# A change to a kernel

A Trainium2 kernel in raw Bass. Each change is traced through the code before it is run; then its result is given, and at the end why.

## The inputs

From the reference program:

~~~python
kernel_name = 'mk_early_fusion_d1_tok_img512_r4_073b1d'
~~~

The reference program's inputs, by name, type and shape:

~~~text
x: float32 [16, 3, 176, 208]
txt: float32 [16, 128, 128]
L0_tok_W: float32 [128, 768]
L0_tok_b: float32 [128]
L0_tok_cls_token: float32 [1, 1, 128]
L0_tok_pos_emb: float32 [1, 144, 1]
L0_attn_in_w: float32 [512, 128]
L0_attn_in_b: float32 [512]
L0_attn_conv_w: float32 [256, 1, 4]
L0_attn_conv_b: float32 [256]
L0_attn_xp_w: float32 [288, 256]
L0_attn_xp_b: float32 [288]
L0_attn_dt_w: float32 [256, 256]
L0_attn_dt_b: float32 [256]
L0_attn_A_log: float32 [256, 16]
L0_attn_D_skip: float32 [256]
L0_attn_out_w: float32 [128, 256]
L0_attn_out_b: float32 [128]
L0_attn_ln_g: float32 [128]
L0_attn_ln_b: float32 [128]
L0_ffn_Wr: float32 [128, 8]
L0_ffn_W1: float32 [8, 128, 512]
L0_ffn_b1: float32 [8, 512]
L0_ffn_W2: float32 [8, 512, 128]
L0_ffn_b2: float32 [8, 128]
~~~

## The kernel

This version passes the check below. Parts that the changes do not touch are left out, as marked.

~~~python
from contextlib import ExitStack
import concourse.bass as bass
from concourse import mybir
ALU = mybir.AluOpType
ACT = mybir.ActivationFunctionType
AX = mybir.AxisListType
F32 = mybir.dt.float32
BF16 = mybir.dt.bfloat16
I32 = mybir.dt.int32
P = 128
B = 16
NPATCH = 143
TI = NPATCH + 1
T = TI + 128
KT = 6
NH = 2
NS = 16
KC = 4
E = 8
FT = 4
CAP = 1024
CHUNK = 512
LOG_FLOOR = -13.815510557964274
# ... lines 24 to 30 stand in the diff
def each_batch(eng, body):
    body(0, 0, True)
    body(1, 1, True)
    with eng.Fori(1, B // 2) as i:
        for s in range(2):
            body(i * 2 + s, s, False)
def skewed(eng, head, tail):
    head(0, 0, True)
    head(1, 1, True)
    tail(0, 0, True)
    head(2, 0, False)
    tail(1, 1, True)
    with eng.Fori(1, B // 2 - 1) as i:
        for s in range(2):
            head(i * 2 + s + 1, 1 - s, False)
            tail(i * 2 + s, s, False)
    head(B - 1, 1, False)
    tail(B - 2, 0, False)
    tail(B - 1, 1, False)
def nothing(*_):
    pass
def build_program(nc, patches, txt, tokw, tok_rows, tok_cols, vecs, inw, convw, xpw, xpb, dtw, alog, outw, wr,
                  w1, w2, ident_c, sel_c, group_c, below_c, mean_c, bits_i, bits_f, out):
    h_save = nc.dram_tensor("h_save", [P, B, T], F32, kind="Internal").ap()
    with ExitStack() as ctx:
        def sb(name, shape, dt=F32):
            return ctx.enter_context(nc.sbuf_tensor(name, shape, dt))
        def sem(name):
            return ctx.enter_context(nc.semaphore(name))
        bank = [ctx.enter_context(nc.psum_tensor(f"bank{i}", [P, 512], F32)) for i in range(8)]
        WORK = 10952
        work = sb("work", [P, WORK])
        xn = sb("xn", [P, B, T])
        xs = sb("xs", [P, B, NH, T])
        dt = sb("dt", [P, B, NH, T])
        dtx = sb("dtx", [P, B, NH, T])
        bc = sb("bc", [96, B, T], BF16)
        vec = sb("vec", [P, NV])
        hvec = sb("hvec", [P, NV])
        ident = sb("ident", [P, P])
# ... lines 71 to 77 stand in the diff
        dtw_s = sb("dtw_s", [P, NH, NH * P])
        outw_s = sb("outw_s", [P, NH, P])
        convw_s = sb("convw_s", [P, NH * KC])
        negA = sb("negA", [P, NH, NS])
        wr_s = sb("wr_s", [P, E])
        def view(arr, off, *shape, rows=P, dtype=F32):
            size = 1
            for d in shape:
                size *= d
            v = arr[0:rows, off:off + (size if dtype != BF16 else size // 2)]
            if dtype != F32:
                v = v.bitcast(dtype)
            names = "abcd"[:len(shape)]
            return v if len(shape) == 1 else v.rearrange(
                f"p ({' '.join(names)}) -> p {' '.join(names)}", **dict(zip(names, shape)))
        hT = view(work, 0, B, T)
        oT = dt[:, :, :, :].rearrange("p b h t -> p (b h t)")[:, 0:B * T].rearrange("p (b t) -> p b t", b=B)
        class Scratch:
            def __init__(self, off=B * T):
                self.off = off
            def take(self, *shape, **kw):
                size = 1
                for d in shape:
                    size *= d
                v = view(work, self.off, *shape, **kw)
                self.off += size if kw.get("dtype") != BF16 else size // 2
                assert self.off <= WORK, self.off
                return v
            def two(self, *shape, **kw):
                return [self.take(*shape, **kw) for _ in range(2)]
        def row(arr, b):
            return arr[:, bass.ds(b, 1), :].rearrange("p o t -> p (o t)")
        def both(arr, b):
            return arr[:, bass.ds(b, 1), :, :].rearrange("p o h t -> p (o h) t")
        stage_done = [sem(f"stage{k}_done") for k in range(9)]
        def fence(eng, k):
            eng.drain().then_inc(stage_done[k], 1)
            eng.wait_ge(stage_done[k], 4)
        passed = sem("passed")
        def apart(eng):
            eng.sem_inc(passed, 1)
        block = ctx.enter_context(nc.Block())
        consts_in, late_in, text_in, tok_mm, tok_ev = (
            sem(n) for n in ("consts_in", "late_in", "text_in", "tok_mm", "tok_ev"))
        pat_in = [sem(f"pat_in{s}") for s in range(2)]
        m = Scratch()
        pat = m.two(KT, TI)
        tokw_s = m.take(KT, P)
        tokr_s = m.take(P, rows=3)
        tokc_s = m.take(TI, rows=3)
        EARLY = [(vec[:, :], vecs), (tokw_s, tokw), (tokr_s, tok_rows), (tokc_s, tok_cols), (meanm[:, :], mean_c)]
        LATE = [(ident[:, :], ident_c), (inw_s[:, :], inw), (convw_s[:, :], convw), (xpw_s[:, :, :], xpw),
                (xpb_s[:, :], xpb), (dtw_s[:, :, :], dtw), (negA[:, :, :], alog), (outw_s[:, :, :], outw),
                (wr_s[:, :], wr), (sel[:, :, :], sel_c)]
        def tok_sync(sp):
            for dst, src in EARLY:
                sp.dma_start(dst, src).then_inc(consts_in, 16)
            def load(b, s, first):
                if not first:
                    sp.wait_ge(tok_mm, b - 1)
                sp.dma_start(pat[s], patches[bass.ds(b, 1)].rearrange("o p k n -> (o p) k n")).then_inc(pat_in[s], 16)
            each_batch(sp, load)
        def tok_pool(pool):
            pool.dma_start(hT[:, :, TI:T], txt).then_inc(text_in, 16)
            for dst, src in LATE:
                pool.dma_start(dst, src).then_inc(late_in, 16)
        def tok_pe(pe):
            pe.wait_ge(consts_in, 16 * len(EARLY))
            def tok(b, s, first):
# ... lines 147 to 150 left out
                for k in range(KT):
                    mm = nc.tensor.matmul(bank[s][:, 0:TI], tokw_s[:, k, :], pat[s][:, k, :], start=False,
                                          stop=(k == KT - 1))
                mm.then_inc(tok_mm, 1)
            each_batch(pe, tok)
        def tok_act(act):
            def evict(b, s, first):
                act.wait_ge(tok_mm, b + 1)
                nc.scalar.copy(row(hT, b)[:, 0:TI], bank[s][:, 0:TI]).then_inc(tok_ev, 1)
# ... lines 160 to 163 left out
        class LayerNorm:
            def __init__(self, name, src, dst):
                self.src, self.dst = src, dst
                self.mean, self.cent, self.sq, self.var, self.log, self.rstd, self.out = (
                    sem(f"{name}_{n}") for n in ("mean", "cent", "sq", "var", "log", "rstd", "out"))
            def pe(self, pe):
                def mean(b, s, first):
                    if not first:
                        pe.wait_ge(self.cent, b - 1)
                    nc.tensor.matmul(bank[s][:, 0:T], meanm[:, :], row(self.src, b), start=True,
# ... lines 174 to 181 left out
            def act(self, act):
# ... lines 183 to 188 left out
                def rstd(b, s, first):
                    act.wait_ge(self.var, b + 1)
                    nc.scalar.activation(ln_log[s], bank[2 + s][:, 0:T], ACT.Ln,
                                         bias=vec[:, V_EPS:V_EPS + 1]).then_inc(self.log, 1)
# ... lines 193 to 195 left out
                    nc.scalar.activation(ln_rs[s], ln_log[s], ACT.Exp, scale=-0.5).then_inc(self.rstd, 1)
                skewed(act, square, rstd)
            def dve(self, dve, finish=None):
                def center(b, s, first):
                    dve.wait_ge(self.mean, b + 1)
                    nc.vector.tensor_tensor(row(self.dst, b), row(self.src, b), bank[s][:, 0:T],
                                            ALU.subtract).then_inc(self.cent, 1)
                def scale(b, s, first):
                    dve.wait_ge(self.rstd, b + 1)
                    nc.vector.tensor_tensor(row(self.dst, b), row(self.dst, b), ln_rs[s],
                                            ALU.mult).then_inc(self.out, 1)
                    if finish:
                        finish(b, s, first)
                skewed(dve, center, scale)
        ln_in = LayerNorm("ln_in", hT, xn)
        in_mm, in_ev, conv_mm, conv_th, conv_half, conv_out = (
            sem(n) for n in ("in_mm", "in_ev", "conv_mm", "conv_th", "conv_half", "conv_out"))
        negA_exp, setup_ok, h_saved = sem("negA_exp"), sem("setup_ok"), sem("h_saved")
        m = Scratch()
        xpad, cth, chalf = m.two(NH, T + KC - 1), m.two(NH, T), m.two(NH, T)
        def conv_setup_dve(dve):
            dve.wait_ge(late_in, 16 * len(LATE))
            dve.wait_ge(consts_in, 16 * len(EARLY))
            for h in range(NH):
# ... lines 220 to 232 stand in the diff
                if not first:
                    pe.wait_ge(in_ev, b - 1)
                for h in range(NH):
                    mm = nc.tensor.matmul(bank[4 * s + h][:, 0:T], inw_s[:, h * P:(h + 1) * P], row(xn, b),
                                          start=True, stop=True)
                mm.then_inc(in_mm, 1)
            def conv(b, s, first):
                pe.wait_ge(in_ev, b + 1)
                if not first:
                    pe.wait_ge(conv_half, b - 1)
                for h in range(NH):
                    for k in range(KC):
                        mm = nc.tensor.matmul(bank[4 * s + 2 + h][:, 0:T], diag[:, h, k, :],
                                              xpad[s][:, h, k:k + T], start=(k == 0), stop=(k == KC - 1))
                mm.then_inc(conv_mm, 1)
            skewed(pe, inproj, conv)
        def conv_act(act):
            act.wait_ge(late_in, 16 * len(LATE))
            nc.scalar.activation(negA[:, :, :], negA[:, :, :], ACT.Exp).then_inc(negA_exp, 1)
            act.wait_ge(setup_ok, SETUP)
            def evict(b, s, first):
                act.wait_ge(in_mm, b + 1)
                if not first:
                    act.wait_ge(conv_mm, b - 1)
                for h in range(NH):
                    a = nc.scalar.activation(xpad[s][:, h, KC - 1:], bank[4 * s + h][:, 0:T], ACT.Identity,
                                             bias=vec[:, V_INB + h:V_INB + h + 1])
                a.then_inc(in_ev, 1)
            def gate(b, s, first):
# ... lines 262 to 264 left out
                for h in range(NH):
                    a = nc.scalar.activation(cth[s][:, h, :], bank[4 * s + 2 + h][:, 0:T], ACT.Tanh, scale=0.5,
                                             bias=hvec[:, V_CB + h:V_CB + h + 1])
                a.then_inc(conv_th, 1)
                for h in range(NH):
                    a = nc.scalar.activation(chalf[s][:, h, :], bank[4 * s + 2 + h][:, 0:T], ACT.Identity, scale=0.5,
                                             bias=hvec[:, V_CB + h:V_CB + h + 1])
                a.then_inc(conv_half, 1)
            skewed(act, evict, gate)
        def conv_dve(dve):
            def silu(b, s, first):
                dve.wait_ge(conv_th, b + 1)
                dve.wait_ge(conv_half, b + 1)
                nc.vector.scalar_tensor_tensor(both(xs, b), cth[s], 1.0, chalf[s], ALU.add,
                                               ALU.mult).then_inc(conv_out, 1)
            each_batch(dve, silu)
        (xp_mm, dtin_ev, bcf_ev, dt_mm, dt_abs, dt_exp, dt_log, dt_relu, dt_ser, dt_mask, dt_sel, dt_ok, dtx_ok,
         bc_cp, bc_sub, bz) = (sem(n) for n in (
# ... lines 283 to 286 left out
        dser, dmask = m.take(NH, T), m.take(NH, T, dtype=I32)
        bcf, bcr = m.two(T, rows=32), m.take(T, rows=32)
        bcq = m.take(T, rows=32, dtype=BF16)
        def steps_pe(pe):
            def xproj(b, s, first):
# ... lines 292 to 294 left out
                for k in range(NH):
                    nc.tensor.matmul(bank[3 * s][0:32, 0:T], xpw_s[:, k, 0:32], both(xs, b)[:, k, :],
                                     start=(k == 0), stop=(k == NH - 1))
                for h in range(NH):
                    for k in range(NH):
                        mm = nc.tensor.matmul(bank[3 * s + 1 + h][:, 0:T], xpw_s[:, k, 32 + h * P:32 + (h + 1) * P],
                                              both(xs, b)[:, k, :], start=(k == 0), stop=(k == NH - 1))
                mm.then_inc(xp_mm, 1)
            def steps(b, s, first):
# ... lines 304 to 306 left out
                for h in range(NH):
                    for k in range(NH):
                        mm = nc.tensor.matmul(bank[6 + h][:, 0:T], dtw_s[:, k, h * P:(h + 1) * P],
                                              dtin[s][:, k, :], start=(k == 0), stop=(k == NH - 1))
                mm.then_inc(dt_mm, 1)
            skewed(pe, xproj, steps)
        def steps_act(act):
            nc.scalar.preload_act_table_set("natural_log_exp_and_others")
            def evict(b, s, first):
# ... lines 316 to 318 left out
                for h in range(NH):
                    a = nc.scalar.activation(dtin[s][:, h, :], bank[3 * s + 1 + h][:, 0:T], ACT.Identity,
                                             bias=vec[:, V_DTIN + h:V_DTIN + h + 1])
# ... lines 322 to 324 left out
                nc.scalar.activation(bcf[s], bank[3 * s][0:32, 0:T], ACT.Identity, bias=xpb_s[:, :]).then_inc(bcf_ev, 1)
            def softplus(b, s, first):
# ... lines 327 to 330 left out
                for h in range(NH):
                    a = nc.scalar.activation(dexp[s][:, h, :], bank[6 + h][:, 0:T], ACT.Abs,
                                             bias=vec[:, V_DTB + h:V_DTB + h + 1])
                a.then_inc(dt_abs, 1)
                act.wait_ge(dt_abs, b + 1)
                nc.scalar.activation(dexp[s], dexp[s], ACT.Exp, scale=-1.0).then_inc(dt_exp, 1)
                act.wait_ge(dt_exp, b + 1)
                nc.scalar.activation(dlog[s], dexp[s], ACT.Ln, bias=1.0).then_inc(dt_log, 1)
            skewed(act, evict, softplus)
        def steps_dve(dve):
            def one(b, s, first):
                dve.wait_ge(dt_abs, b + 1)
                for h in range(NH):
                    a = nc.vector.tensor_scalar(drel[s][:, h, :], bank[6 + h][:, 0:T],
                                                vec[:, V_DTB + h:V_DTB + h + 1], 0.0, ALU.add, ALU.max)
                a.then_inc(dt_relu, 1)
                dve.wait_ge(dt_exp, b + 1)
                nc.vector.tensor_scalar(dser, dexp[s], 1.0 / 3, -0.5, ALU.mult, ALU.add).then_inc(dt_ser, 1)
                nc.vector.tensor_scalar(dmask, dexp[s], SERIES_BELOW, None, ALU.is_lt).then_inc(dt_mask, 1)
                dve.wait_ge(dt_ser, 3 * b + 1)
                nc.vector.tensor_tensor(dser, dser, dexp[s], ALU.mult).then_inc(dt_ser, 1)
                dve.wait_ge(dt_ser, 3 * b + 2)
                nc.vector.scalar_tensor_tensor(dser, dser, 1.0, dexp[s], ALU.add, ALU.mult).then_inc(dt_ser, 1)
# ... lines 354 to 356 left out
                apart(dve)
                nc.vector.copy_predicated(dlog[s], dmask, dser).then_inc(dt_sel, 1)
                dve.wait_ge(dt_sel, b + 1)
                nc.vector.tensor_tensor(both(dt, b), dlog[s], drel[s], ALU.add).then_inc(dt_ok, 1)
            each_batch(dve, one)
        def steps_pool(pool):
            def one(b, s, first):
                pool.wait_ge(bcf_ev, b + 1)
                apart(pool)
                nc.gpsimd.tensor_copy(row(bc, b)[0:32, :], bcf[s]).then_inc(bc_cp, 1)
                pool.wait_ge(bc_cp, 3 * b + 1)
                apart(pool)
                nc.gpsimd.tensor_tensor(bcr, bcf[s], row(bc, b)[0:32, :], ALU.subtract).then_inc(bc_sub, 1)
                pool.wait_ge(bc_sub, 2 * b + 1)
                apart(pool)
                nc.gpsimd.tensor_copy(bcq, bcr).then_inc(bc_cp, 1)
                pool.wait_ge(bc_cp, 3 * b + 2)
                apart(pool)
                nc.gpsimd.tensor_copy(row(bc, b)[32:64, :], bcq).then_inc(bc_cp, 1)
                nc.gpsimd.tensor_tensor(row(bc, b)[64:96, :], bcr, bcq, ALU.subtract).then_inc(bc_sub, 1)
                pool.wait_ge(bc_cp, 3 * b + 3)
                pool.wait_ge(bc_sub, 2 * b + 2)
                pool.wait_ge(dt_ok, b + 1)
                apart(pool)
                nc.gpsimd.tensor_tensor(both(dtx, b), both(dt, b), both(xs, b), ALU.mult).then_inc(dtx_ok, 1)
            each_batch(pool, one)
        TILE = max(NH * g * (1 + tl) for _, tl, g in RANGES)
        m = Scratch(0)
        s_mask, s_u = m.take(TILE), m.take(TILE)
# ... lines 386 to 404 stand in the diff
                return buf[:, 0:self.segs * (1 + self.tl)]
            def seg(self, buf):
                return self.flat(buf).rearrange("p (s t) -> p s t", s=self.segs)
            def body(self, buf):
                return self.seg(buf)[:, :, 1:]
            def body_bh(self, buf):
                return self.seg(buf).rearrange("p (b h) t -> p b h t", h=NH)[:, :, :, 1:]
            def array(self, arr):
                return arr[:, bass.ds(self.g * self.gb, self.gb), :, self.t0:self.t0 + self.tl]
            def rows_bc(self):
                return bc[:, bass.ds(self.g * self.gb, self.gb), self.t0:self.t0 + self.tl]
            def per_token(self, ap):
                return ap[:, 0:self.gb * self.tl].rearrange("p (b o t) -> p b o t", b=self.gb, o=1).to_broadcast(
# ... lines 418 to 453 stand in the diff
                nc.tensor.matmul(bank[x.s][:, 0:n], sel[:, bass.ds(x.n, 1), :].rearrange("p o m -> p (o m)"),
                                 x.rows_bc(), start=True, stop=True).then_inc(S["bmm"], 1)
                until(pe, "ccopy", x.k - 2)
# ... lines 457 to 531 stand in the diff
                                               ALU.mult).then_inc(S["inp"], 1)
                until(dve, "decay", x.k)
# ... lines 534 to 557 stand in the diff
        zth, zhalf = m.two(NH, T), m.two(NH, T)
        def gate_pe(pe):
            def z(b, s, first):
                if not first:
                    pe.wait_ge(z_half, b - 1)
                for h in range(NH):
                    mm = nc.tensor.matmul(bank[2 * s + h][:, 0:T], inw_s[:, (NH + h) * P:(NH + h + 1) * P],
                                          row(xn, b), start=True, stop=True)
                mm.then_inc(z_mm, 1)
            def outproj(b, s, first):
                pe.wait_ge(yz_ok, b + 1)
                if not first:
                    pe.wait_ge(o_ok, b - 1)
                for k in range(NH):
                    mm = nc.tensor.matmul(bank[4 + s][:, 0:T], outw_s[:, k, :], both(dtx, b)[:, k, :],
                                          start=(k == 0), stop=(k == NH - 1))
                mm.then_inc(o_mm, 1)
            skewed(pe, z, outproj)
        def gate_act(act):
            def one(b, s, first):
                act.wait_ge(z_mm, b + 1)
                if not first:
                    act.wait_ge(z_silu, b - 1)
                for h in range(NH):
                    a = nc.scalar.activation(zth[s][:, h, :], bank[2 * s + h][:, 0:T], ACT.Tanh, scale=0.5,
                                             bias=hvec[:, V_INB + NH + h:V_INB + NH + h + 1])
                a.then_inc(z_th, 1)
                for h in range(NH):
                    a = nc.scalar.activation(zhalf[s][:, h, :], bank[2 * s + h][:, 0:T], ACT.Identity, scale=0.5,
                                             bias=hvec[:, V_INB + NH + h:V_INB + NH + h + 1])
                a.then_inc(z_half, 1)
            each_batch(act, one)
        def gate_dve(dve):
            def silu(b, s, first):
                dve.wait_ge(z_th, b + 1)
                dve.wait_ge(z_half, b + 1)
                nc.vector.scalar_tensor_tensor(both(dtx, b), zth[s], 1.0, zhalf[s], ALU.add,
                                               ALU.mult).then_inc(z_silu, 1)
                dve.wait_ge(z_silu, b + 1)
                nc.vector.tensor_tensor(both(dtx, b), both(dtx, b), both(xs, b), ALU.mult).then_inc(yz_ok, 1)
            def residual(b, s, first):
                dve.wait_ge(o_mm, b + 1)
                nc.vector.scalar_tensor_tensor(row(oT, b), bank[4 + s][:, 0:T], vec[:, V_OUTB:V_OUTB + 1],
                                               row(xn, b), ALU.add, ALU.add).then_inc(o_ok, 1)
            skewed(dve, silu, residual)
        ln_blk = LayerNorm("ln_blk", oT, oT)
        aff_ok, h2_ok = sem("aff_ok"), sem("h2_ok")
        def block_dve(dve):
            def add(b, s, first):
                dve.wait_ge(ln_blk.out, b + 1)
                nc.vector.tensor_scalar(row(oT, b), row(oT, b), vec[:, V_LNG:V_LNG + 1], vec[:, V_LNB:V_LNB + 1],
                                        ALU.mult, ALU.add).then_inc(aff_ok, 1)
                dve.wait_ge(aff_ok, b + 1)
                nc.vector.tensor_tensor(row(hT, b), row(hT, b), row(oT, b), ALU.add).then_inc(h2_ok, 1)
            dve.wait_ge(h_back, 16)
            ln_blk.dve(dve, finish=add)
        ln_moe = LayerNorm("ln_moe", hT, xn)
        bigx = xs[:, :, :, :].rearrange("p b h t -> p (b h t)")
        bigd = dt[:, :, :, :].rearrange("p b h t -> p (b h t)")
        bigy = dtx[:, :, :, :].rearrange("p b h t -> p (b h t)")
        lg_mm, lg_ev, lg_moved, rt_in, rt_pe, rt_dve, rt_act, rt_cand, wt_moved, w_in = (
            sem(n) for n in ("lg_mm", "lg_ev", "lg_moved", "rt_in", "rt_pe", "rt_dve", "rt_act", "rt_cand", "wt_moved",
                             "w_in"))
        lg = view(bigy, 0, B, T, rows=E)
        wrow = view(bigy, 0, B * T, rows=32)
        wq = view(bigy, B * T, B * T, rows=32, dtype=BF16)
# ... lines 624 to 627 left out
        bitI, bitF = view(bigx, T * 5 + 2 * P, NBITS, dtype=I32), view(bigx, T * 5 + 2 * P + 32, NBITS)
        sm = view(bigx, T * 5 + 2 * P + 64, 32)
        smi = sm.bitcast(I32)
        rowv = view(bigx, T * 5 + 2 * P + 96, P, rows=1)
        rowe = view(bigx, T * 5 + 3 * P + 96, E, rows=1)
        rowx = view(bigx, T * 5 + 3 * P + 96 + E, P, rows=1)
# ... lines 634 to 644 left out
        def logits_act(act):
            def one(b, s, first):
                act.wait_ge(lg_mm, b + 1)
                nc.scalar.copy(row(lg, b), bank[s][0:E, 0:T]).then_inc(lg_ev, 1)
            each_batch(act, one)
        def route_sync(sp):
            sp.wait_ge(lg_ev, B)
            for e in range(E):
                sp.dma_start(lgr[e * B:(e + 1) * B, :], lg[e:e + 1, :, :]).then_inc(lg_moved, 16)
            sp.wait_ge(rt_dve, R_WEIGHTS)
            for e in range(E):
                sp.dma_start(wrow[NS + e:NS + e + 1, :].rearrange("e (b t) -> e b t", b=B),
                             pick[e * B:(e + 1) * B, :]).then_inc(wt_moved, 16)
        R_BITS = 8
        R_WEIGHTS = R_BITS + 3 * NBITS + 11
        def route_pe(pe):
            n = [0]
            def mm(out_, lhsT, rhs, ve, ac=0):
# ... lines 663 to 669 left out
            nc.tensor.transpose(bank[4][0:1, 0:P], col(C_MAX), ident[:, :]).then_inc(rt_pe, 1)
            mm(bank[5][:, 0:1], rowx[:, :], ident[0:1, 0:1], 4)
            mm(bank[6][:, 0:1], group, col(C_SUM), 5, 1)
            with pe.Fori(0, NBITS) as i:
# ... lines 674 to 676 left out
            mm(bank[4][:, 0:1], group, col(C_GT), base + 2)
            mm(bank[5][:, 0:1], below, col(C_EQ), base + 4)
        def route_act(act):
            act.wait_ge(rt_dve, 5)
            nc.scalar.activation(prob, lgr, ACT.Exp, bias=col(C_NEG), accum_out=col(C_SUM)).then_inc(rt_act, 1)
        def route_dve(dve):
# ... lines 683 to 690 left out
            did(nc.vector.tensor_reduce(col(C_MAX), lgr, AX.X, ALU.max))
            dve.wait_ge(rt_pe, 1)
            did(nc.vector.tensor_reduce(rowe, bank[4][0:1, 0:P].rearrange("p (e b) -> p e b", e=E), AX.X,
                                        ALU.max))
            did(nc.vector.tensor_copy(rowx.rearrange("p (e b) -> p e b", e=E),
                                      rowe.rearrange("p (e o) -> p e o", o=1).to_broadcast([1, E, B])))
            dve.wait_ge(rt_pe, 2)
            did(nc.vector.tensor_scalar(col(C_NEG), bank[5][:, 0:1], -1.0, None, ALU.mult))
            dve.wait_ge(rt_pe, 3)
            did(nc.vector.reciprocal(col(C_INV), bank[6][:, 0:1]))
            did(nc.vector.tensor_scalar(prob, prob, col(C_INV), None, ALU.mult))
            did(nc.vector.memset(coli(C_THR), 0))
            assert n[0] == R_BITS
            with dve.Fori(0, NBITS) as i:
                nc.vector.tensor_tensor(coli(C_CAND), coli(C_THR), bitI[:, bass.ds(i, 1)],
                                        ALU.bitwise_or).then_inc(rt_cand, 1)
                dve.wait_ge(rt_cand, i + 1)
                nc.vector.tensor_scalar(flag, prob, col(C_CAND), None, ALU.is_ge, ALU.add,
                                        accum_out=col(C_CNT)).then_inc(rt_dve, 1)
                dve.wait_ge(rt_pe, i + 4)
                nc.vector.tensor_scalar(coli(C_ADD), bank[7][:, 0:1], float(CAP), bitF[:, bass.ds(i, 1)], ALU.is_ge,
                                        ALU.mult).then_inc(rt_dve, 1)
# ... lines 713 to 717 left out
            did(nc.vector.tensor_reduce(col(C_GT), flag, AX.X, ALU.add))
            did(nc.vector.tensor_scalar(lgr, prob, col(C_THR), None, ALU.is_equal))
            did(nc.vector.tensor_reduce(col(C_EQ), lgr, AX.X, ALU.add))
            did(nc.vector.tensor_tensor_scan(pick, ones_t, lgr, 0.0, ALU.mult, ALU.add))
            dve.wait_ge(rt_pe, 3 + NBITS + 2)
            did(nc.vector.tensor_scalar(pick, pick, bank[5][:, 0:1], bank[4][:, 0:1], ALU.add, ALU.add))
            did(nc.vector.tensor_scalar(pick, pick, float(CAP), None, ALU.is_le))
            did(nc.vector.tensor_tensor(pick, pick, lgr, ALU.mult))
            did(nc.vector.tensor_tensor(pick, pick, flag, ALU.add))
            did(nc.vector.tensor_tensor(pick, pick, prob, ALU.mult))
# ... lines 728 to 739 left out
        M = {n: sem(f"moe_{n}") for n in ("hid", "gelu", "out", "wmm", "oev", "scaled", "added")}
        stored = sem("stored")
        hflat = work[:, 0:B * T]
        xflat = xn[:, :, :].rearrange("p b t -> p (b t)")
        def experts(eng, before, head, tail, after):
            def chunk(c, n):
                before(c, n)
                head(c, n, 0, 0)
                for e in range(E):
                    if e + 1 < E:
                        head(c, n, e + 1, (e + 1) % 2)
                    tail(c, n, e, e % 2)
                after(c, n)
            with eng.Fori(0, B * T // CHUNK) as c:
                chunk(c, CHUNK)
            chunk(B * T // CHUNK, B * T % CHUNK)
        def tokens(arr, c, n):
            return arr[:, bass.ds(c * CHUNK, n)]
        def moe_pe(pe):
            pe.wait_ge(w_in, 32)
            def hidden(c, n, e, s):
                k = c * E + e
                for f in range(FT):
                    pe.wait_ge(M["gelu"], k * FT + (f + 1))
                    nc.tensor.matmul(bank[f][:, 0:n], w1_s[:, bass.ds(e, 1), f * P:(f + 1) * P].rearrange(
                        "p o m -> p (o m)"), tokens(xflat, c, n), start=True, stop=True).then_inc(M["hid"], 1)
            def outputs(c, n, e, s):
                k = c * E + e
                pe.wait_ge(M["scaled"], k + 1)
                nc.tensor.matmul(bank[6 + s][:, 0:n], sel[:, bass.ds(e + NS, 1), :].rearrange("p o m -> p (o m)"),
                                 tokens(wsp, c, n), start=True, stop=True).then_inc(M["wmm"], 1)
                pe.wait_ge(M["oev"], k + 1)
                for f in range(FT):
                    pe.wait_ge(M["gelu"], k * FT + (f + 1 + FT))
                    mm = nc.tensor.matmul(bank[4 + s][:, 0:n], w2_s[:, bass.ds(e, 1), f * P:(f + 1) * P].rearrange(
                        "p o m -> p (o m)"), hid[s][:, f, 0:n], start=(f == 0), stop=(f == FT - 1))
                mm.then_inc(M["out"], 1)
            pe.sem_inc(M["out"], 2)
            experts(pe, nothing, hidden, outputs, nothing)
        def moe_act(act):
            act.sem_inc(M["gelu"], FT)
            act.sem_inc(M["oev"], 2)
            def gelu(c, n, e, s):
                k = c * E + e
                act.wait_ge(M["out"], k + 1)
                for f in range(FT):
                    act.wait_ge(M["hid"], k * FT + (f + 1))
                    nc.scalar.activation(hid[s][:, f, 0:n], bank[f][:, 0:n], ACT.Gelu,
                                         bias=vec[:, bass.ds(e * FT + (V_B1 + f), 1)]).then_inc(M["gelu"], 1)
            def evict(c, n, e, s):
                k = c * E + e
                act.wait_ge(M["out"], k + 3)
                act.wait_ge(M["added"], k + 1)
                nc.scalar.activation(part[s][:, 0:n], bank[4 + s][:, 0:n], ACT.Identity,
                                     bias=vec[:, bass.ds(e + V_B2, 1)]).then_inc(M["oev"], 1)
            experts(act, nothing, gelu, evict, nothing)
        def moe_dve(dve):
            dve.sem_inc(M["scaled"], 2)
            dve.sem_inc(M["added"], 2)
            def add(c, n, e, s):
# ... lines 800 to 802 left out
                nc.vector.tensor_tensor(part[s][:, 0:n], part[s][:, 0:n], bank[6 + s][:, 0:n],
                                        ALU.mult).then_inc(M["scaled"], 1)
                dve.wait_ge(M["scaled"], k + 3)
                dve.wait_ge(M["added"], k + 2)
                nc.vector.tensor_tensor(tokens(hflat, c, n), tokens(hflat, c, n), part[s][:, 0:n],
                                        ALU.add).then_inc(M["added"], 1)
            experts(dve, nothing, nothing, add, nothing)
        def moe_sync(sp):
            def store(c, n):
                sp.wait_ge(M["added"], c * E + (E + 2))
                sp.dma_start(out[:, bass.ds(c * CHUNK, n)], tokens(hflat, c, n)).then_inc(stored, 16)
            with sp.Fori(0, B * T // CHUNK) as c:
                store(c, CHUNK)
            store(B * T // CHUNK, B * T % CHUNK)
            sp.wait_ge(stored, 16 * (B * T // CHUNK + 1))
        @block.sync
        def _(sp):
# ... lines 820 to 825 left out
            for dst, src in ((group, group_c), (below, below_c), (bitI, bits_i), (bitF, bits_f)):
                sp.dma_start(dst, src).then_inc(rt_in, 16)
# ... lines 828 to 832 left out
        def _(pe):
# ... lines 834 to 841 left out
        def _(act):
# ... lines 843 to 851 left out
        def _(dve):
            for k, stage in enumerate((nothing, ln_in.dve, lambda e: (conv_setup_dve(e), conv_dve(e)), steps_dve,
# ... lines 854 to 860 left out
        def _(pool):
            for k, stage in enumerate((tok_pool, nothing, nothing, steps_pool, lambda e: (e.wait_ge(h_saved, 16), scan_pool(e)),
                                       nothing, nothing, nothing, nothing)):
                stage(pool)
                fence(pool, k)
def kernel(x, txt, L0_tok_W, L0_tok_b, L0_tok_cls_token, L0_tok_pos_emb, L0_attn_in_w, L0_attn_in_b, L0_attn_conv_w,
# ... lines 867 to 881 left out
    patches = np.asarray(x).reshape(B, 3, 11, 16, 13, 16).transpose(0, 3, 5, 1, 2, 4).reshape(B, KT, P, NPATCH)
# ... lines 883 to 889 left out
    for j in range(32):
        sel[:, j, j] = 0.5 if j < NS else 1
    q = np.arange(P)
    same = q[:, None] // B == q[None] // B
    bits = (1 << np.arange(NBITS - 1, -1, -1)).astype(np.int32)
    arrays = {
# ... lines 896 to 900 left out
        "vecs": np.concatenate([
            cols(L0_attn_in_b), cols(L0_attn_conv_b), cols(xpb[2 * NS:]), cols(L0_attn_dt_b), cols(L0_attn_D_skip),
# ... lines 903 to 905 left out
        "convw": np.asarray(L0_attn_conv_w).reshape(NH, P, KC).transpose(1, 0, 2).reshape(P, NH * KC),
        "xpw": halves(np.asarray(L0_attn_xp_w).T),
        "xpb": xpb[:2 * NS].reshape(-1, 1),
# ... lines 909 to 914 left out
        "ident_c": np.eye(P, dtype=f32),
# ... lines 916 to 924 left out
    for name, a in arrays.items():
        ins[name + "_in"] = np.ascontiguousarray(a)
        aps[name] = nc.dram_tensor(name + "_in", a.shape, mybir.dt.from_np(a.dtype), kind="ExternalInput").ap()
    out = nc.dram_tensor("out", (P, B * T), F32, kind="ExternalOutput").ap()
    build_program(nc, **aps, out=out)
    r = run_bass_kernel_spmd(nc, [ins], core_ids=[0])
    return r.results[0]["out"].reshape(P, B, T).transpose(1, 2, 0)
~~~

## The check

Each version is built for the chip and then run in the instruction-level simulator with its race detector on. The run must end, and the outputs must be finite and agree with the reference within bounds. A version can fail by a data race, a semaphore race, a deadlock, NaN or inf, wrong values, a read of memory that it has not written, or a refusal by the build. The simulator fills memory that was never written with NaN and refuses most reads of bytes that still belong to an earlier tile.

## Change 1, to the kernel above

~~~diff
--- before.py
+++ after.py
@@ -24,7 +24,8 @@
 LOG_EPS_HALF = 9.210340371976184
 SERIES_BELOW = 1.0 / 128
 NBITS = 30
-RANGES = [(0, 64, 8), (64, T - 64, 2)]
+S_GONE = -104.0
+RANGES = [(0, 16, 16), (16, 48, 8), (64, T - 64, 2)]
 V_INB, V_CB, V_DTIN, V_DTB, V_D, V_OUTB, V_LNG, V_LNB, V_EPS, V_LE, V_B1 = 0, 4, 6, 8, 10, 12, 13, 14, 15, 16, 17
 V_B2 = V_B1 + E * FT
 NV = V_B2 + E
@@ -71,7 +72,6 @@
         sel = sb("sel", [96, 32, P], BF16)
         meanm = sb("meanm", [P, P])
         diag = sb("diag", [P, NH, KC, P])
-        diagD = sb("diagD", [P, NH, P])
         xpb_s = sb("xpb_s", [32, 1])
         inw_s = sb("inw_s", [P, 2 * NH * P])
         xpw_s = sb("xpw_s", [P, NH, 32 + NH * P])
@@ -220,13 +220,11 @@
                 for k in range(KC):
                     nc.vector.tensor_scalar(diag[:, h, k, :], ident[:, :], convw_s[:, h * KC + k:h * KC + k + 1],
                                             None, ALU.mult).then_inc(setup_ok, 1)
-                nc.vector.tensor_scalar(diagD[:, h, :], ident[:, :], vec[:, V_D + h:V_D + h + 1], None,
-                                        ALU.mult).then_inc(setup_ok, 1)
                 nc.vector.memset(xpad[h][:, :, 0:KC - 1], 0.0).then_inc(setup_ok, 1)
             nc.vector.tensor_scalar(hvec[:, :], vec[:, :], 0.5, None, ALU.mult).then_inc(setup_ok, 1)
             dve.wait_ge(negA_exp, 1)
             nc.vector.tensor_scalar(negA[:, :, :], negA[:, :, :], -1.0, None, ALU.mult).then_inc(setup_ok, 1)
-        SETUP = NH * (KC + 2) + 2
+        SETUP = NH * (KC + 1) + 2
         def conv_pe(pe):
             pe.wait_ge(setup_ok, SETUP)
             def inproj(b, s, first):
@@ -386,19 +384,28 @@
         s_a, s_L, s_w = m.two(TILE), m.two(TILE), m.two(TILE)
         s_c = m.two(512)
         carryL, carryH = m.take(NS, B * NH), m.take(NS, B * NH)
+        s_max, s_dead, ones_c = m.take(NS), m.take(NS), m.take(1)
+        alive = m.take(NS, rows=1, dtype=I32)
         S = {n: sem(f"scan_{n}") for n in ("bmm", "cmm", "ccopy", "clip", "logsum", "logtail", "decay", "gate", "src",
-                                           "inp", "state", "tail", "out", "ymm")}
-        s_zero, s_pads, s_yD, s_yev = sem("scan_zero"), sem("scan_pads"), sem("scan_yD"), sem("scan_yev")
-        def scan_starts(eng, *names):
-            for n in names:
+                                           "inp", "state", "tail", "out", "added")}
+        OF = {"pe": ("bmm", "cmm"), "act": ("ccopy", "decay", "gate"), "pool": ("out", "added"),
+              "dve": ("clip", "logsum", "logtail", "src", "inp", "state", "tail")}
+        s_zero, s_pads, s_skip, s_flag, s_count = (
+            sem(n) for n in ("scan_zero", "scan_pads", "scan_skip", "scan_flag", "scan_count"))
+        s_yD = sem("scan_yD")
+        LAST = len(RANGES) - 1
+        def tiles_before(r):
+            return sum(B // gb * NS for _, _, gb in RANGES[:r])
+        def scan_starts(eng, who):
+            for n in OF[who]:
                 eng.sem_inc(S[n], 2)
         def until(eng, name, k):
             eng.wait_ge(S[name], k + 3)
         class Tile:
-            def __init__(self, r, g, n, s):
+            def __init__(self, r, n, g, s):
                 self.t0, self.tl, self.gb = RANGES[r]
-                self.first = r == 0
-                self.k = sum(B // gb * NS for _, _, gb in RANGES[:r]) + g * NS + n
+                self.carried, self.carries = r > 0, r < LAST
+                self.k = tiles_before(r) + n * (B // self.gb) + g
                 self.g, self.n, self.s = g, n, s
                 self.segs = self.gb * NH
             def flat(self, buf):
@@ -418,36 +425,36 @@
                     [P, self.gb, NH, self.tl])
             def carry(self, arr):
                 return arr[:, bass.ds(self.n, 1), bass.ds(self.g * self.segs, self.segs)].rearrange("p o s -> p (o s)")
-        def one_range(eng, r, before_group, head, tail, after_group):
-            with eng.Fori(0, B // RANGES[r][2]) as g:
-                before_group(r, g)
-                head(Tile(r, g, 0, 0))
-                with eng.Fori(0, NS // 2 - 1) as i:
-                    for s in range(2):
-                        head(Tile(r, g, i * 2 + s + 1, 1 - s))
-                        tail(Tile(r, g, i * 2 + s, s))
-                head(Tile(r, g, NS - 1, 1))
-                tail(Tile(r, g, NS - 2, 0))
-                tail(Tile(r, g, NS - 1, 1))
-                after_group(r, g)
-        def tiles(eng, before_group, head, tail, after_group):
-            for r in range(len(RANGES)):
-                one_range(eng, r, before_group, head, tail, after_group)
-        def group_number(r, g):
-            return sum(B // gb for _, _, gb in RANGES[:r]) + g
+        def tiles(eng, who, before_range, head, tail):
+            def run(r, tile, count):
+                head(tile(0, 0))
+                if count > 2:
+                    with eng.Fori(0, count // 2 - 1) as i:
+                        for s in range(2):
+                            head(tile(i * 2 + s + 1, 1 - s))
+                            tail(tile(i * 2 + s, s))
+                head(tile(count - 1, 1))
+                tail(tile(count - 2, 0))
+                tail(tile(count - 1, 1))
+            before_range(0)
+            run(0, lambda n, s: Tile(0, n, 0, s), NS)
+            for r in range(1, len(RANGES)):
+                before_range(r)
+                eng.wait_ge(s_flag, r)
+                groups = B // RANGES[r][2]
+                with eng.Fori(0, NS) as n:
+                    with eng.If(eng.value_load(alive[0:1, bass.ds(n, 1)], min_val=0, max_val=P) != 0):
+                        run(r, lambda g, s: Tile(r, n, g, s), groups)
+                    with eng.Else():
+                        eng.drain().then_inc(s_skip, 1)
+                        for name in OF[who]:
+                            eng.sem_inc(S[name], groups)
         def scan_pe(pe):
-            scan_starts(pe, "bmm", "cmm", "ymm")
-            def start_y(r, g):
-                pe.wait_ge(s_yev, group_number(r, g) + 1)
-                t0, tl, gb = RANGES[r]
-                half = gb // 2
-                for j in range(2):
-                    y = bank[4 + j][:, 0:half * NH * tl].rearrange("p (b h t) -> p b h t", b=half, h=NH)
-                    for h in range(NH):
-                        mm = nc.tensor.matmul(y[:, :, h, :], diagD[:, h, :],
-                                              xs[:, bass.ds(g * gb + j * half, half), h, t0:t0 + tl],
-                                              start=(h == 0), stop=False, skip_group_check=True)
-                mm.then_inc(s_yD, 1)
+            scan_starts(pe, "pe")
+            def count_dead(r):
+                if r:
+                    pe.wait_ge(s_count, 2 * r - 1)
+                    nc.tensor.matmul(bank[4][0:1, 0:NS], ones_c, s_dead, start=True, stop=True).then_inc(s_count, 1)
             def spread(x):
                 n = x.gb * x.tl
                 until(pe, "src", x.k - 2)
@@ -457,75 +464,71 @@
                 nc.tensor.matmul(bank[2 + x.s][:, 0:n],
                                  sel[:, bass.ds(x.n + NS, 1), :].rearrange("p o m -> p (o m)"),
                                  x.rows_bc(), start=True, stop=True).then_inc(S["cmm"], 1)
-            def add_y(x):
-                until(pe, "out", x.k)
-                for j in range(2):
-                    half = x.segs // 2
-                    mm = nc.tensor.matmul(bank[4 + j][:, 0:half * x.tl], ident[:, :],
-                                          x.body(s_w[x.s])[:, j * half:(j + 1) * half, :], start=False,
-                                          stop=False, skip_group_check=True)
-                mm.then_inc(S["ymm"], 1)
-            tiles(pe, start_y, spread, add_y, nothing)
+            tiles(pe, "pe", count_dead, spread, nothing)
         def scan_act(act):
-            scan_starts(act, "ccopy", "decay", "gate")
-            act.sem_inc(s_yev, 1)
+            scan_starts(act, "act")
             act.wait_ge(h_saved, 16)
             def head(x):
                 until(act, "clip", x.k)
                 until(act, "state", x.k - 2)
                 nc.scalar.activation(x.body(s_a[x.s]), x.body(s_u), ACT.Exp).then_inc(S["decay"], 1)
+                until(act, "logtail" if x.carries else "logsum", x.k)
+                nc.scalar.activation(x.flat(s_L[x.s]), x.flat(s_L[x.s]), ACT.Tanh, scale=0.5,
+                                     bias=vec[:, V_LE:V_LE + 1]).then_inc(S["gate"], 1)
                 until(act, "cmm", x.k)
                 until(act, "out", x.k - 2)
                 nc.scalar.copy(s_c[x.s][:, 0:x.gb * x.tl], bank[2 + x.s][:, 0:x.gb * x.tl]).then_inc(S["ccopy"], 1)
-                until(act, "logtail" if x.first else "logsum", x.k)
-                nc.scalar.activation(x.flat(s_L[x.s]), x.flat(s_L[x.s]), ACT.Tanh, scale=0.5,
-                                     bias=vec[:, V_LE:V_LE + 1]).then_inc(S["gate"], 1)
-            def end(r, g):
-                t0, tl, gb = RANGES[r]
-                until(act, "ymm", Tile(r, g, NS - 1, 1).k)
-                half = gb // 2
-                for j in range(2):
-                    a = nc.scalar.copy(xs[:, bass.ds(g * gb + j * half, half), :, t0:t0 + tl],
-                                       bank[4 + j][:, 0:half * NH * tl].rearrange("p (b h t) -> p b h t", b=half, h=NH))
-                a.then_inc(s_yev, 1)
-            tiles(act, nothing, head, nothing, end)
+            tiles(act, "act", nothing, head, nothing)
         def scan_dve(dve):
-            scan_starts(dve, "clip", "logsum", "src", "inp", "state", "tail", "logtail")
+            scan_starts(dve, "dve")
             dve.wait_ge(h_saved, 16)
-            def range_setup(r):
+            def before_range(r):
                 t = Tile(r, 0, 0, 0)
+                if r:
+                    until(dve, "added", t.k - 1)
+                    nc.vector.tensor_reduce(s_max, carryL, AX.X, ALU.max).then_inc(s_zero, 1)
+                    dve.wait_ge(s_zero, 8 * r + 1)
+                    nc.vector.tensor_scalar(s_dead, s_max, S_GONE, None, ALU.is_le).then_inc(s_count, 1)
+                    dve.wait_ge(s_count, 2 * r)
+                    nc.vector.tensor_scalar(alive, bank[4][0:1, 0:NS], -1.0, float(P), ALU.mult,
+                                            ALU.add).then_inc(s_flag, 1)
                 nc.vector.memset(t.flat(s_mask), 1.0).then_inc(s_zero, 1)
-                dve.wait_ge(s_zero, 7 * r + 1)
+                dve.wait_ge(s_zero, 8 * r + (2 if r else 1))
                 for buf in (s_mask, *s_a, s_u, *s_w):
                     nc.vector.memset(t.seg(buf)[:, :, 0:1], 0.0).then_inc(s_zero, 1)
-                dve.wait_ge(s_zero, 7 * r + 7)
+                if not r:
+                    nc.vector.memset(ones_c, 1.0).then_inc(s_zero, 1)
+                    for h in range(NH):
+                        a = nc.vector.tensor_scalar(xs[:, :, h, :], xs[:, :, h, :], vec[:, V_D + h:V_D + h + 1], None,
+                                                    ALU.mult)
+                    a.then_inc(s_yD, 1)
+                dve.wait_ge(s_zero, 8 * r + 8)
             def head(x):
                 until(dve, "decay", x.k - 1)
                 until(dve, "logsum", x.k - 1)
-                if not x.first:
-                    nc.vector.tensor_copy(x.seg(s_u)[:, :, 0:1], x.carry(carryL).rearrange(
-                        "p (s o) -> p s o", o=1)).then_inc(s_pads, 1)
+                if x.carried:
+                    nc.vector.tensor_scalar(x.seg(s_u)[:, :, 0:1], x.carry(carryL).rearrange(
+                        "p (s o) -> p s o", o=1), 1.0, None, ALU.mult).then_inc(s_pads, 1)
                 for h in range(NH):
                     a = nc.vector.tensor_scalar(x.body_bh(s_u)[:, :, h, :], x.array(dt)[:, :, h, :],
                                                 negA[:, h, bass.ds(x.n, 1)], LOG_FLOOR, ALU.mult, ALU.max)
                 a.then_inc(S["clip"], 1)
-                until(dve, "bmm", x.k)
-                until(dve, "ymm", x.k - 2)
-                nc.vector.tensor_tensor(x.body_bh(s_w[x.s]), x.array(dtx), x.per_token(bank[x.s]),
-                                        ALU.mult).then_inc(S["src"], 1)
-                if not x.first:
-                    nc.vector.tensor_copy(x.seg(s_w[x.s])[:, :, 0:1], x.carry(carryH).rearrange(
-                        "p (s o) -> p s o", o=1)).then_inc(s_pads, 1)
-                    dve.wait_ge(s_pads, 2 * (x.k - NS * (B // RANGES[0][2])) + 2)
                 until(dve, "clip", x.k)
                 until(dve, "inp", x.k - 2)
                 nc.vector.tensor_tensor_scan(x.flat(s_L[x.s]), x.flat(s_mask), x.flat(s_u), 0.0, ALU.mult,
                                              ALU.add).then_inc(S["logsum"], 1)
-                if x.first:
+                if x.carries:
                     until(dve, "logsum", x.k)
-                    nc.vector.tensor_copy(x.carry(carryL), x.seg(s_L[x.s])[:, :, x.tl:].rearrange(
-                        "p s o -> p (s o)")).then_inc(S["logtail"], 1)
+                    nc.vector.tensor_scalar(x.carry(carryL), x.seg(s_L[x.s])[:, :, x.tl:].rearrange(
+                        "p s o -> p (s o)"), 1.0, None, ALU.mult).then_inc(S["logtail"], 1)
             def tail(x):
+                until(dve, "bmm", x.k)
+                until(dve, "added", x.k - 2)
+                nc.vector.tensor_tensor(x.body_bh(s_w[x.s]), x.array(dtx), x.per_token(bank[x.s]),
+                                        ALU.mult).then_inc(S["src"], 1)
+                if x.carried:
+                    nc.vector.tensor_scalar(x.seg(s_w[x.s])[:, :, 0:1], x.carry(carryH).rearrange(
+                        "p (s o) -> p s o", o=1), 1.0, None, ALU.mult).then_inc(s_pads, 1)
                 until(dve, "gate", x.k)
                 until(dve, "src", x.k)
                 nc.vector.scalar_tensor_tensor(x.body(s_w[x.s]), x.body(s_L[x.s]), 1.0, x.body(s_w[x.s]), ALU.add,
@@ -534,24 +537,25 @@
                 until(dve, "inp", x.k)
                 nc.vector.tensor_tensor_scan(x.flat(s_w[x.s]), x.flat(s_a[x.s]), x.flat(s_w[x.s]), 0.0, ALU.mult,
                                              ALU.add).then_inc(S["state"], 1)
-                if x.first:
+                if x.carries:
                     until(dve, "state", x.k)
-                    nc.vector.tensor_copy(x.carry(carryH), x.seg(s_w[x.s])[:, :, x.tl:].rearrange(
-                        "p s o -> p (s o)")).then_inc(S["tail"], 1)
-            for r in range(len(RANGES)):
-                if r:
-                    until(dve, "ymm", Tile(r, 0, 0, 0).k - 1)
-                range_setup(r)
-                one_range(dve, r, nothing, head, tail, nothing)
+                    nc.vector.tensor_scalar(x.carry(carryH), x.seg(s_w[x.s])[:, :, x.tl:].rearrange(
+                        "p s o -> p (s o)"), 1.0, None, ALU.mult).then_inc(S["tail"], 1)
+            tiles(dve, "dve", before_range, head, tail)
         def scan_pool(pool):
-            scan_starts(pool, "out")
-            def times_c(x):
-                until(pool, "tail" if x.first else "state", x.k)
+            scan_starts(pool, "pool")
+            pool.wait_ge(s_yD, 1)
+            def sum_up(x):
+                until(pool, "tail" if x.carries else "state", x.k)
                 until(pool, "ccopy", x.k)
                 apart(pool)
                 nc.gpsimd.tensor_tensor(x.body_bh(s_w[x.s]), x.body_bh(s_w[x.s]), x.per_token(s_c[x.s]),
                                         ALU.mult).then_inc(S["out"], 1)
-            tiles(pool, nothing, nothing, times_c, nothing)
+                until(pool, "out", x.k)
+                until(pool, "added", x.k - 1)
+                apart(pool)
+                nc.gpsimd.tensor_tensor(x.array(xs), x.array(xs), x.body_bh(s_w[x.s]), ALU.add).then_inc(S["added"], 1)
+            tiles(pool, "pool", nothing, nothing, sum_up)
         z_mm, z_th, z_half, z_silu, yz_ok, o_mm, o_ok, h_back = (
             sem(n) for n in ("z_mm", "z_th", "z_half", "z_silu", "yz_ok", "o_mm", "o_ok", "h_back"))
         m = Scratch()
~~~

### Trace

1. The hunks, in order.
 - `S_GONE` is added. `RANGES` becomes three ranges: (0,16,16), (16,48,8), (64,208,2), with T = 272.
 - `diagD` and its two setup instructions go; `SETUP` changes to `NH * (KC + 1) + 2`.
 - Scan scratch gains `s_max`, `s_dead`, `ones_c` and `alive`. `ymm` becomes `added`; `s_yev` goes; `s_skip`, `s_flag`, `s_count` come.
 - `Tile` is numbered n-major, with `carried`/`carries`.
 - `tiles` gets a per-n `If`/`Else` on `alive`.
 - PE loses the y accumulation in banks 4 and 5 and gains a count matmul into bank 4.
 - ACT moves `ccopy` after `gate` and loses `end`.
 - DVE moves `src` into `tail`, scales `xs` by D and computes `alive`.
 - Pool sums into `xs`.

2. Setup count. Per h there are 4 diag instructions and one memset, so 10; `hvec` and the negation add 2, so 12. `SETUP` = 2*5+2 = 12. Closed.

3. Space and shapes. TILE = max(2*16*17, 2*8*49, 2*2*209) = max(544, 784, 836) = 836. Eight buffers take 6688, `s_c` 1024, carries 2*16*32 = 1024, the new ones 16+16+1+16. The sum is 8785, under 10952. Matmul widths gb*tl are 256, 384 and 416, all within one 512-column bank.

4. Tile numbers. The ranges hold 16, 32 and 128 tiles, starting at k = 0, 16, 48. In range 1, n=3, g=1 gives k = 16+6+1 = 23, s = 1. Group counts 2 and 8 are even, so slot equals k parity everywhere. For count 2, `run` issues head 0, head 1, tail 0, tail 1. A dead n adds `groups` to every name in `OF[who]`, so totals match a live n for every name except `logtail` and `tail` in range 2, which nothing waits for there; the start offset 2 and `k + 3` agree.

5. `s_zero`. Range 0: mask 1, six pads 7, `ones_c` 8; waits 1 and 8. Range 1: reduce 9 (wait 8+1), mask 10 (wait 8+2), pads 16 (wait 16). Range 2: 17, 18, 24. All agree.

6. Does the new order deadlock? DVE head(k+1) waits `decay` k. ACT head(k) waits `clip` k and `state` k-2, both issued earlier. Before that, ACT head(k-1) needed `cmm` k-1 and `out` k-3. PE for k-1 needs `src` k-3 and `ccopy` k-3; Pool for k-3 needs that tail, already issued. DVE tail(k) then waits `bmm` k, which needs only `src` k-2, and `added` k-2. No cycle.

7. Slot reuse. `s_u` is rewritten after `decay` k-1 and `logsum` k-1. `s_a` is written after `state` k-2. `s_L` is rewritten after `inp` k-2, which itself followed `gate`, which followed `logtail`. `s_w` is rewritten after `added` k-2. `s_c` after `out` k-2, bank 2+s after `ccopy` k-2, bank s after `src` k-2. All hold.

8. The wait on `s_pads` is gone. Can a scan read a stale pad? The `s_u` pad write precedes the two clip instructions, and the scan waits for `clip` k. The `s_w` pad write precedes the `inp` instruction, and the state scan waits for `inp` k. The Trainium skill states that the Vector queue is strict FIFO and that one intervening Vector op, or the semaphore, removes the stale read. Both are present here. Closed.

9. The skip path. A dead n runs `eng.drain().then_inc(s_skip, 1)` and then the `sem_inc` calls. By the skill's PSUM page a drain waits for the engine to go idle, so an early increment cannot stand in for an unfinished live tile. A wait on a dead k-2 therefore also covers the live tile before it. Nothing waits on `s_skip`, so its several incrementers meet no wait.

10. The count exchange. DVE writes `s_dead` and raises `s_count` to 2r-1; PE waits for that, sums with `ones_c` into bank 4 rows 0:1, and raises it to 2r. DVE reads bank 4 only after 2r. The values alternate 1, 2, 3, 4. `ones_c` was set before `s_zero` 8, long before the first `s_count`. Output [1,16] from [128,1] and [128,16] is legal; the int32 result P minus count is exact. `alive` is written before any engine passes `s_flag` r.

11. Rewrite of `alive` for range 2: have all readers of range 1 finished? Pool: DVE waits `added` 47, reached only after Pool's last `value_load`. PE: `s_count` 4 comes after its loop. DVE: own program order. ACT: if n=15 is live, DVE waited for `gate` 47, so its load is done. If n=15 is dead in range 1, ACT only loads, drains and increments `decay`, `gate`, `ccopy`, and DVE waits for none of those before writing `alive`. That is an unordered write-after-read for the trailing dead n.

12. How live is that? It needs every partition, batch and half at n=15 to reach -104 in 16 tokens, a mean of -6.5 per token. `alog` and `dt` come from inputs that are left out, so it cannot be settled. In time, ACT's short path should be far ahead: DVE first goes through Pool's last sums, a reduce and a PE round trip. Whether the detector counts a register load as a reader is also not shown. The gap stands as a possible fault, not a certain one.

13. Values. `xs` is scaled by D in place before `s_yD`, and Pool waits for `s_yD` 1 before adding. `dtx` was already made from unscaled `xs` in the preceding stage, behind a fence. Pool's adds are chained by `until(pool, "added", x.k - 1)`. The final gate reads `xs` after the stage fence. A dead n has L at or below -104, where exp(L) underflows in fp32 to nothing; the gate and the decayed state vanish as well. `carryL` of a dead n stays at its old value, so it remains dead in range 2, and stale `carryH` is not read.

14. Engine rules. Pool operands are all SBUF; the PSUM copy to `s_c` stays on ACT. The Vector instructions take one PSUM input each. The spelling of `eng.Else()` and of `value_load` rests on the builder and is not judged.

15. Weighing. Counts, slots, pads and numerics close. The riskiest new access is the second write of `alive`; for PE and Pool it is closed by `dve.wait_ge(s_count, 2 * r)` and `until(dve, "added", t.k - 1)`, while ACT is covered only when n=15 is live. That leaves a data race as the leading alternative, dependent on unseen data. A narrow pass is forecast.

Verdict before the run: it passes the check (chance of passing: 55 in 100).

### Result

The version failed with a data race.

~~~text
RaceCondition: Single-core race (core 0)
WRITE(work) without proper synchronization with prior op READ(work) which is Activation_sequencer instruction #747, but this WRITE is only synchronized with Activation_sequencer instructions through #742.
Prior Instruction I-1812 : ACT TensorLoad out=[R[Activation_tmp_load_work_1805]] in=[dt.int32@work_set:R[Activation_tmp_1810][[10952, 1], [1, 1]], dt.int32@work_set:R[Activation_tpb_base_hi][[10952, 1], [1, 1]]] 
Current Instruction I-3035 : DVE TensorScalarPtr wait:S[scan_count]>=4 out=[dt.int32@work_set+8769:[[10952, 1], [1, 16]]] in=[dt.float32@bank4_set:[[512, 1], [1, 16]], -1, 128] op0=AluOpType.mult reverse0=False op1=AluOpType.add reverse1=False apply_transpose=False is_tensor_scalar_addr=False is_scalar_tensor_tensor=False is_tensor_tensor_scan=False negate_second_output=False  update:S[scan_flag]++1
~~~

## Trying a fix

Step 11 found this: I-1812 is ACT's `alive` load (#747), I-3035 the DVE rewrite for `r = 2`. `scan_count` 4 orders it only through ACT #742. Separate rows per range remove the rewrite; an added ACT signal would need another count.

~~~diff
--- before.py
+++ after.py
@@ -386,5 +386,5 @@
         carryL, carryH = m.take(NS, B * NH), m.take(NS, B * NH)
         s_max, s_dead, ones_c = m.take(NS), m.take(NS), m.take(1)
-        alive = m.take(NS, rows=1, dtype=I32)
+        alive = [m.take(NS, rows=1, dtype=I32) for _ in RANGES[1:]]
         S = {n: sem(f"scan_{n}") for n in ("bmm", "cmm", "ccopy", "clip", "logsum", "logtail", "decay", "gate", "src",
                                            "inp", "state", "tail", "out", "added")}
@@ -444,5 +444,5 @@
                 groups = B // RANGES[r][2]
                 with eng.Fori(0, NS) as n:
-                    with eng.If(eng.value_load(alive[0:1, bass.ds(n, 1)], min_val=0, max_val=P) != 0):
+                    with eng.If(eng.value_load(alive[r - 1][0:1, bass.ds(n, 1)], min_val=0, max_val=P) != 0):
                         run(r, lambda g, s: Tile(r, n, g, s), groups)
                     with eng.Else():
@@ -491,5 +491,5 @@
                     nc.vector.tensor_scalar(s_dead, s_max, S_GONE, None, ALU.is_le).then_inc(s_count, 1)
                     dve.wait_ge(s_count, 2 * r)
-                    nc.vector.tensor_scalar(alive, bank[4][0:1, 0:NS], -1.0, float(P), ALU.mult,
+                    nc.vector.tensor_scalar(alive[r - 1], bank[4][0:1, 0:NS], -1.0, float(P), ALU.mult,
                                             ALU.add).then_inc(s_flag, 1)
                 nc.vector.memset(t.flat(s_mask), 1.0).then_inc(s_zero, 1)
~~~

Range 2's flags go to columns 8785 to 8800, which no range 1 load reads, and each row is written once before its `s_flag` value. Later reuse of `work` stands behind the stage fence. Space becomes 8801 of 10952 words, and no semaphore count changes. What remains open is range 2 itself: the run stopped before its tiles, so a second fault there could still show. Chance of passing: 84 in 100.

The patched version passed the check.

The run confirms that a separate `alive` row for each later range ends the race, and that the run also gets through range 2, though which of its tiles were live is not printed; the patched version was not run on a chip. The patch cures the fault: range 2's flags no longer overwrite bytes that an ACT load may still read. It adds no wait and gives up 16 columns of `work`. "an added ACT signal would need another count" does not hold: for a dead n ACT already raises `gate` by `groups` after its load, so by the code `until(dve, "gate", t.k - 1)` before the rewrite would order it with no new count; that was not run.

## Why change 1 failed

The rule that decides is the message's own: a write needs synchronization with every earlier reader of its bytes on another engine, sequencer loads included. Before the change no flags were loaded and every engine ran every tile, so nothing of this kind was rewritten.

By the code the chip likely reads the same value: an unordered load can only be of a dead n, whose `carryL` is unchanged, so 0 is rewritten as 0.

The trace in hindsight. Step 11 reached the fault, down to the engine and the case: "That is an unordered write-after-read for the trailing dead n." Step 12 then talked it down. It argued "ACT's short path should be far ahead", which is timing and not order; the Trainium skill's page "Trainium Architecture — The Big Picture" says that the engines run in parallel and synchronize only through semaphores. It also doubted whether a register load counts as a reader, although `value_load(alive...)` plainly reads `work`.

The flags are there so that the `Else` branch can be taken, so a trailing dead n had to be weighed as a case that happens.

Step 13 noted that a dead n stays dead in range 2 but did not join this to step 11: it makes the racing values equal, which concerns harm, not the verdict. The counts in steps 2, 3 and 5 recompute correctly: 12, 8785, and 8, 16, 24.

To carry over. When a buffer read by another engine is rewritten for a later phase, check for each such reader, on its skip branch too, a semaphore path from its last load to the rewrite; an engine expected to be ahead in time is not ordered.
